# A change to a kernel

A Trainium2 kernel in raw Bass. Each change is traced through the code before it is run; then its result is given, and at the end why.

## The inputs

From the reference program:

~~~python
kernel_name = 'mk_gnn_resnorm_d2_gnn_r8_3acd85'
~~~

The reference program's inputs, by name, type and shape:

~~~text
x: float32 [12500, 32]
src: int32 [400000]
dst: int32 [400000]
edge_attr_32: float32 [400000, 32]
L0_gnn_W1: float32 [32, 32]
L0_gnn_att_s1: float32 [2, 16]
L0_gnn_att_d1: float32 [2, 16]
L0_gnn_b1: float32 [32]
L0_gnn_ea1: float32 [1]
L0_gnn_W2: float32 [32, 32]
L0_gnn_att_s2: float32 [2, 16]
L0_gnn_att_d2: float32 [2, 16]
L0_gnn_b2: float32 [32]
L0_gnn_W3: float32 [32, 32]
L0_gnn_att_s3: float32 [1, 32]
L0_gnn_att_d3: float32 [1, 32]
L0_gnn_b3: float32 [32]
L1_gnn_W1: float32 [96, 64]
L1_gnn_b1: float32 [64]
L1_gnn_W2: float32 [64, 32]
L1_gnn_b2: float32 [32]
~~~

## The kernel

This version passes the check below. Parts that the changes do not touch are left out, as marked.

~~~python
import concourse.bass as bass
from concourse import mybir
from contextlib import ExitStack
N_NODES, N_EDGES, F = 12500, 400000, 32
HID = 64
P = 128
NT = 98
NP = P * NT
NQ = 4
L = 512
SQ = 32
W = L // SQ
NB = 4
NI = 196 // NB
NC = 196
# ... lines 16 to 18 left out
TAILS = (352, 320)
NF = NC - len(TAILS)
FULL = NF * NQ * L
assert EP == N_EDGES and NF * L + sum(TAILS) == Q and all(0 < c <= L and c % SQ == 0 for c in TAILS)
ROW = F + 2
OW = F + 4
BIG = float(2 ** 126)
TU = 7
NU = NT // TU
TN = 14
NN = NT // TN
LEAD = L
SAMPLES = NT * 8
BLK = 7
NBLK = NT // BLK
KT = -(-(P * NBLK + SAMPLES) // P)
SLOTS = 14
assert LEAD == L
# ... lines 37 to 42 stand in the diff
def need(eng, sem, value):
    if isinstance(value, int) and value <= 0:
        return
    eng.wait_ge(sem, value)
def build(nc, I, out):
    fp32, bf16, i32 = mybir.dt.float32, mybir.dt.bfloat16, mybir.dt.int32
    ALU, ACT, AX = mybir.AluOpType, mybir.ActivationFunctionType, mybir.AxisListType
    ctx = ExitStack()
    with ctx:
        ctx.enter_context(nc.allow_non_contiguous_dma(reason="small parameter and index loads"))
        def dram(name, shape, dt):
            return nc.dram_tensor(name, shape, dt, kind="Internal").ap()
        def sb(name, shape, dt=fp32):
            return ctx.enter_context(nc.sbuf_tensor(name, shape, dt))
        def sem(name):
            return ctx.enter_context(nc.semaphore(name))
        def view(t, offset, dims, parts=P, p0=0):
            row = 1
            for n in t.shape[1:]:
                row *= n
            return bass.AP(tensor=t, offset=offset + p0 * row, ap=[[row, parts]] + dims)
        dstp = I["dst"]
        rrow = dram("rrow", (NC * NQ * L, 1), bf16)
        table = dram("table", (NP, F), fp32)
        adtable = dram("adtable", (NP, 2), fp32)
        aux = dram("aux", (EL, 2), fp32)
        tablex = dram("tablex", (NP, HID), fp32)
        adx = dram("adx", (NP, HID), fp32)
        auxx = dram("auxx", (EL, HID), fp32)
# ... lines 72 to 78 left out
        idx_all = sb("idx_all", [P, NC + NB, W], i32)
# ... lines 80 to 105 left out
        w_x = sb("w_x", [P, 4, 2, HID])
# ... lines 107 to 112 left out
        riota = view(nodebuf, 12 * L, [[1, SAMPLES]])
        first_pair = view(x1_nm, 0, [[1, SAMPLES]])
        kid = sb("kid", [P, KT])
        kid_last = sb("kid_last", [P, KT])
        row_cnt = sb("row_cnt", [P, KT])
        blk_odd = sb("blk_odd", [P, NBLK])
        j_half = sb("j_half", [P, BLK])
        miota = sb("miota", [P, P])
        rows_below = sb("rows_below", [P, NBLK])
        pair_row = sb("pair_row", [P, KT])
        pair_blk = sb("pair_blk", [P, KT])
        pair_p = sb("pair_p", [P, KT])
        pair_i = sb("pair_i", [P, KT])
        rowidx = sb("rowidx", [P, KT], i32)
        bound = sb("bound", [P, KT, BLK])
        below = sb("below", [P, KT, BLK])
        is_i = sb("is_i", [P, KT, NBLK])
        nid_half = sb("nid_half", [P, NT])
# ... lines 131 to 136 stand in the diff
        r_sb = [sb(f"r_sb{b}", [P, L]) for b in range(2)]
        adf = [sb(f"adf{b}", [P, L]) for b in range(2)]
        u_sb = sb("u_sb", [P, L])
        pc = sb("pc", [P, L])
        mb = [sb(f"mb{b}", [P, L + 1]) for b in range(2)]
        s_b = [sb(f"s_b{b}", [P, L]) for b in range(2)]
        d_b = [sb(f"d_b{b}", [P, L]) for b in range(2)]
        dm_t = sb("dm_t", [P, 2, W, SQ])
        o_sb = [sb(f"o_sb{b}", [P, W, OW]) for b in range(2)]
        gx = g
        xd_in = [sb(f"xd_in{b}", [P, W, HID]) for b in range(2)]
        xds = [[adf[b], h_sb[b]] for b in range(2)]
        pre = [pc, mb[0]]
        xe_t = [sb(f"xe_t{b}", [P, L]) for b in range(2)]
        hid = d_b
        ends = sb("ends", [P, 3, OW])
        m4 = sb("m4", [P, 4, TN, 2])
        nm = sb("nm", [P, TN, 2])
# ... lines 155 to 165 left out
        Z0 = THX0 + 2 * TN * HID
        Z1, Z2 = Z0 + TN * F, Z0 + 2 * TN * F
        assert Z2 + TN * F <= 2 * TU * L
        ng = view(nodebuf, 0, [[OW, NT], [1, OW]])
        thx = [view(nodebuf, THX0 + b * TN * HID, [[HID, TN], [1, HID]]) for b in range(2)]
        z, z2, e_sb = (view(nodebuf, at, [[F, TN], [1, F]]) for at in (Z0, Z1, Z2))
        xn = [view(xe_t[b], 0, [[F, TN], [1, F]]) for b in range(2)]
        xt = view(u_sb, 0, [[P, 4], [1, P]])
        spare = s_b + d_b + adf + [u_sb]
        row_ids = [rowbuf[:, t, :] if t < SLOTS else spare[t - SLOTS][:, :].bitcast(i32) for t in range(KT)]
        x_t = [view(g[u // 2], u % 2 * 4 * P, [[P, 4], [1, P]]) for u in range(NN)]
        sel_p = [view((xd_in + [dm_t])[t // 8], t % 8 * P, [[1, P]]) for t in range(KT)]
        sel_v = [(pc, h_sb[0], h_sb[1], r_sb[0], r_sb[1])[t // 5] for t in range(KT)]
        tdx = g + xd_in + [view(dm_t, 0, [[HID, W], [1, HID]])]
        bank = [ctx.enter_context(nc.psum_tensor(f"bank{k}", [P, 512], fp32)) for k in range(6)]
        xw = ctx.enter_context(nc.psum_tensor("xw", [P, 2, 512], fp32))
        p_r, p_ad, p_as = bank[0:2], bank[2], bank[3]
        p_hid, p_v = (bank[4], bank[5]), bank[3]
        p_xd, p_xs = xw[:, 0, :], (bank[2][:, :], xw[:, 1, :])
        p_t, p_n = bank[0], bank[1:5]
        p_start, p_next = bank[5][:, 0:NT], bank[5][0:P - 1, P:P + 2]
# ... lines 187 to 193 stand in the diff
            "d", "ph", "s", "ts", "td", "tm", "dm", "st0", "st1")}
        e_g = [[sem(f"e_g{k}{h}") for h in range(2)] for k in range(NB)]
        M = {n: sem("m_" + n) for n in (
            "ld0", "ld1", "pr", "rs", "txd", "xds", "pre", "txs", "z", "phid", "rel", "pv", "scan", "out", "st0", "st1")}
# ... lines 198 to 203 stand in the diff
            eng.sem_inc(S[which], 1)
        block = ctx.enter_context(nc.Block())
        def chunk_rows(rows, v):
            if type(v) is int and v >= NF:
                return rows[NQ * first(v):NQ * first(v + 1), :].rearrange("(p j) w -> p (j w)", p=P)
            t = rows[0:FULL, :].rearrange("(v p j) w -> v p (j w)", p=P, j=W)
            return t[v, :, :] if isinstance(v, int) else t[bass.ds(v, 1), :, :].rearrange("v p k -> (v p) k")
        def cols(v, k=None):
            v = v if k is None else v * NB + k
            return TAILS[v - NF] if type(v) is int and v >= NF else L
        def before(v, k=None):
            v = v if k is None else v * NB + k
            return cols(v - 1) if type(v) is int and v > NF else L
        def chunk_tile(t, v, w):
            row = 1
            for n in t.shape[1:]:
                row *= n
            return bass.AP(tensor=t, offset=0, ap=[[row, P], [1, cols(v) // SQ * w]])
        def quarters(rows, v):
            if type(v) is int and v >= NF:
                return rows[NQ * first(v):NQ * first(v + 1), :].rearrange("(q l) w -> q (l w)", q=NQ)
            t = rows[0:FULL, :].rearrange("(v q l) w -> v q (l w)", q=NQ, l=L)
            return t[v, :, :] if isinstance(v, int) else t[bass.ds(v, 1), :, :].rearrange("v q k -> (v q) k")
# ... lines 227 to 230 left out
        def _(eng):
# ... lines 232 to 251 left out
            for v in range(NF, NC):
# ... lines 253 to 262 left out
            def later_inputs():
                for k in range(8):
                    at = (k // 2) * Q + (k % 2) * HALF * L
                    eng.dma_start(dt_[:, k, :], bass.AP(tensor=dstp.tensor, offset=LEAD + at - 1, ap=[[L, HALF], [1, L + 1]]))\
# ... lines 267 to 271 left out
                    par(bias[l][:, :], I[f"L0_gnn_b{l + 1}"].partition_broadcast(P))
                    att_s = I[f"L0_gnn_att_s{l + 1}"]
                    for q in range(NQ):
                        par(att_col[l][q * F:(q + 1) * F, :], att_s.rearrange("a (c b) -> (a c) b", b=1))
                    if l:
                        att_d_rows(l, par)
                par(bias2[:, :], I["L1_gnn_b2"].partition_broadcast(P))
                par(ea_s[:, 0:1], I["L0_gnn_ea1"].partition_broadcast(P))
                for q in range(NQ):
                    at = slice(q * F, (q + 1) * F)
                    par(b_hid[at, :], I["L1_gnn_b1"].rearrange("(h k) -> k h", h=2))
                    par(w_hid[at, :, at], I["L1_gnn_W1"][2 * F:3 * F, :].rearrange("f (h k) -> f h k", h=2))
                    par(w_out[at, :, at], I["L1_gnn_W2"].rearrange("(h k) o -> k h o", h=2))
                    par(w_x[at, q, :, :], I["L1_gnn_W1"][0:2 * F, :].rearrange("(k f) o -> f k o", k=2))
                assert n_par[0] == N_PAR, n_par
                eng.dma_start(x_nm[:, :, :].rearrange("p t f -> p (t f)"), I["x"].rearrange("(p t) f -> p (t f)", t=NT)).then_inc(S["xload"], 16)
            def quarters_r(v):
                t = rrow.rearrange("(v q l) w -> v q (l w)", q=NQ, l=L)
# ... lines 290 to 301 stand in the diff
                n0 = step * NN
                if step:
                    if step < 4:
                        src = bass.AP(tensor=state.tensor, offset=(NQ * first(NC - 1) + TAILS[-1] - 1) * OW, ap=[[0, P], [TAILS[-1] * OW, 3], [1, OW]])
                        for b in range(2):
                            eng.wait_ge(E[f"st{b}"], done_st(step - 1))
                        eng.dma_start(ends[:, :, :], src).then_inc(D["ends"], 16)
                    else:
                        src = bass.AP(tensor=vmax.tensor, offset=(NQ * first(NC - 1) + TAILS[-1] - 1) * F, ap=[[0, P], [TAILS[-1] * F, 3], [1, F]])
                        for b in range(2):
                            eng.wait_ge(M[f"st{b}"], done_st(0))
                        eng.dma_start(ends[:, :, 0:F], src).then_inc(D["ends"], 16)
                if step == 4:
                    return
                w, w_d, h_tab, d_tab, h_src = (F, 2, table, adtable, th) if step < 3 else (HID, HID, tablex, adx, thx)
                for u in range(NN):
                    need(eng, D["tb"], n0 + u + 1)
                    tick(eng, "tickl")
                    d_src = td[:, u * TN:(u + 1) * TN, :] if step < 3 else tdx[u][:, 0:TN, :]
                    for t, k, src in ((d_tab, w_d, d_src), (h_tab, w, h_src[u % 2][:, :, :])):
                        tv = t.rearrange("(p t) c -> p (t c)", t=NT)
                        eng.dma_start(tv[:, u * k * TN:(u + 1) * k * TN], src.rearrange("p t c -> p (t c)")).then_inc(D[f"tst{u % 2}"], 16)
                if step == 0:
                    fill_aux()
                    later_inputs()
                    eng.wait_ge(S["rw"], 1)
                    for k in range(8):
                        at = (k % 2) * HALF * NQ * L + (k // 2) * L
                        n = min(HALF, NF - (k % 2) * HALF)
                        eng.dma_start(bass.AP(tensor=rrow.tensor, offset=at, ap=[[NQ * L, n], [1, L]]), rbf[0:n, k, :]).then_inc(S["rw"], 16)
                    for v, at, f, l, n in pieces:
                        eng.dma_start(bass.AP(tensor=rrow.tensor, offset=v * NQ * L + at, ap=[[NQ * L, 1], [L, NQ], [1, n]]),
                                      view(rbf, L + l, [[2 * L, NQ], [1, n]], parts=1, p0=f - HALF)).then_inc(S["rw"], 16)
                for u in range(NN):
                    eng.wait_ge(n_s[u], (step + 1) * TN * 16)
                for b in range(2):
                    eng.wait_ge(D[f"tst{b}"], TST[b][step + 1])
                t, o = (adtable, aux) if step < 3 else (adx, auxx)
                for q in range(NQ):
                    eng.dma_start(o[q * L:q * L + 1, :], t[bass.ds(head[q], 1), :]).then_inc(D["headw"], 16)
                eng.wait_ge(D["headw"], 16 * NQ * (step + 1))
            for layer in range(3):
# ... lines 344 to 369 stand in the diff
                tick(eng, "tickl")
                load_r(v, b, M[f"ld{b}"])
                eng.dma_start(chunk_tile(xd_in[b], v, HID), chunk_rows(auxx, v)).then_inc(M[f"ld{b}"], 16)
                e_ = I["edge_attr_32"]
                eng.dma_start(xe_t[b][:, :], e_[v, :, :] if isinstance(v, int) else e_[bass.ds(v, 1), :, :].rearrange("v p l -> (v p) l"))\
# ... lines 375 to 387 stand in the diff
                eng.wait_ge(D["xn"], 3 * NN + u + 1)
                a, c = u * TU, (u + 1) * TU
                rows_out = out[0:(P - 1) * NT, :].rearrange("(p t) f -> p (t f)", t=NT)
                for p0, p1 in ((0, 112), (112, P - 1)):
                    eng.dma_start(rows_out[p0:p1, a * F:c * F], x1_nm[p0:p1, a:c, :].rearrange("p t f -> p (t f)")).then_inc(D["out"], 16)
                    n_out += 16
                c = min(c, LAST_P)
                if a < c:
                    eng.dma_start(out[(P - 1) * NT + a:(P - 1) * NT + c, :].rearrange("(p t) f -> p (t f)", p=1),
                                  x1_nm[P - 1:P, a:c, :].rearrange("p t f -> p (t f)")).then_inc(D["out"], 16)
                    n_out += 16
            eng.wait_ge(D["out"], n_out)
            eng.wait_ge(S["fill"], 64)
            eng.wait_ge(S["wide"], NC // 2 * 16)
            for b in range(2):
                eng.wait_ge(M[f"st{b}"], done_st(0))
                eng.wait_ge(D[f"tst{b}"], TST[b][4])
        @block.gpsimd
        def _(eng):
# ... lines 407 to 434 left out
            def search():
                for t in range(KT):
                    eng.wait_ge(S["rowi"], t + 1)
                    eng.indirect_dma_start(row_ids[t], None, dst_rows,
                                           bass.IndirectOffsetOnAxis(ap=rowidx[:, t:t + 1], axis=0)).then_inc(q_row[t], 16)
            def gather_nodes(step):
                src, w = (state, OW) if step < 4 else (vmax, F)
                for t in range(NT):
                    eng.indirect_dma_start(ng[:, t, 0:w], None, src[:, :],
                                           bass.IndirectOffsetOnAxis(ap=last_nm[:, t:t + 1], axis=0)).then_inc(n_g[t // TU], 16)
            def scatter_nodes(step):
                for u in range(NN):
                    need(eng, D["tb"], step * NN + u + 1)
                    for t in range(TN):
                        at = u * TN + t
                        o, i_ = (aux, td[:, at, :]) if step < 3 else (auxx, tdx[u][:, t, :])
                        eng.indirect_dma_start(o[:, :], bass.IndirectOffsetOnAxis(ap=scat_nm[:, at:at + 1], axis=0),
# ... lines 452 to 461 left out
                    eng.wait_ge(S["fill"], 64)
                if step == 3:
                    eng.wait_ge(S["wide"], NC // 2 * 16)
                if step:
                    gather_nodes(step)
                if step == 4:
                    return
                scatter_nodes(step)
                for b in range(2):
                    eng.wait_ge(D[f"tst{b}"], TST[b][step + 1])
            def gather_edges(pass_, n, k, count=W):
                if pass_ == 3:
                    eng.wait_ge(n_s[k], 4 * TN * 16)
                need(eng, S["aidx"], n + 1)
                tick(eng, "tickp")
                for j in range(count):
                    o, t = (g[k][:, j // 2, (j % 2) * F:(j % 2 + 1) * F], table) if pass_ < 3 else (gx[k][:, j, :], tablex)
# ... lines 479 to 487 stand in the diff
            for b in range(2):
                eng.wait_ge(D[f"tst{b}"], TST[b][1])
            for k in range(NB):
                gather_edges(0, k, k)
            for layer in range(3):
                node(layer)
                gather_pass(layer)
# ... lines 495 to 501 stand in the diff
        @block.tensor
        def _(eng):
            eng.wait_ge(S["blk"], 7)
            def products(l):
                eng.matmul(bank[2 + l][:, 0:ROW], w_rep[l][:, :, :].rearrange("o a k -> o (a k)"), w_att[l][:, :],
                           start=True, stop=True).then_inc(S["wpe"], 1)
            eng.wait_ge(S["wrep"], 1)
            products(0)
            eng.wait_ge(S["wnode"], 1)
            for u in range(NN):
                need(eng, D["tb"], u - 1)
                if u % 2 == 0:
                    eng.wait_ge(S["x_t"], 16 * NB)
                for k in range(4):
                    w = min(4, TN - 4 * k)
                    last = eng.matmul(p_n[u % 2 * 2 + k // 2][:, (k % 2) * 4 * ROW:((k % 2) * 4 + w) * ROW], x_t[u][0:w * F, k, :],
                                      w_node[0][0:w * F, 0:w, :].rearrange("p t c -> p (t c)"), start=True, stop=True)
                last.then_inc(D["pn"], 1)
            for t in range(KT):
                eng.wait_ge(S["sel"], t + 1)
                last = eng.matmul(p_start, sel_p[t], view(sel_v[t], t % 5 * NT, [[1, NT]]), start=(t == 0), stop=(t == KT - 1))
            last.then_inc(S["acc"], 1)
            eng.wait_ge(S["start"], 1)
            eng.matmul(p_next, ident[:, 1:P], start_nm[:, 0:2], start=True, stop=True).then_inc(S["acc"], 1)
# ... lines 526 to 529 left out
            def node(step):
                for u in range(NN):
# ... lines 532 to 542 left out
                    for k in range(4):
# ... lines 544 to 547 left out
                        else:
                            o, r = p_n[k][:, 0:w * 2 * HID], w_x[0:w * F, 0:w, :, :].rearrange("p t k c -> p (t k c)")
# ... lines 550 to 553 left out
            for layer in range(3):
                if layer:
                    node(layer)
                def front(i, k):
# ... lines 558 to 561 left out
                    tick(eng, "tickt")
# ... lines 563 to 581 left out
                with eng.Fori(1, NI - 1) as i:
# ... lines 583 to 585 left out
                front(NI - 1, 0)
                source(NI - 2, NB - 1)
                for k in range(1, NB):
                    source(NI - 1, k - 1)
                    front(NI - 1, k)
                source(NI - 1, NB - 1)
            node(3)
            def front(v, b):
                need(eng, M[f"ld{b}"], (v - b) * 24 + 48)
                need(eng, M["rs"], v - 1)
                tick(eng, "tickt")
# ... lines 597 to 609 left out
            with eng.Fori(1, NC // 2 - 1) as i:
# ... lines 611 to 618 left out
        def _(eng):
            def copy(o, i):
                return eng.activation(o, i, ACT.Copy)
            eng.dma_start(idx_all[:, 0:NB, :], I["src"][:, 0:NB, :]).then_inc(S["src"], 16)
# ... lines 623 to 642 left out
            eng.wait_ge(S["src"], 16)
            for k in range(NB):
                copy(idx[k][:, :], idx_all[:, k, :]).then_inc(S["aidx"], 1)
# ... lines 646 to 648 left out
            for t in range(0, KT, 2):
                eng.wait_ge(q_row[t], 16)
                eng.wait_ge(S["bound"], 1)
                for j in range(BLK):
                    count(row_ids[t], bound[:, t, j:j + 1], below[:, t, j:j + 1], L)
            eng.dma_start(idx_all[:, NB:, :], I["src"][:, NB:, :]).then_inc(S["src"], 16)
            eng.wait_ge(S["par"], N_PAR * 16)
            eng.activation(ea_s[:, 1:2], ea_s[:, 0:1], ACT.Tanh).then_inc(S["act0"], 1)
            eng.wait_ge(S["src"], 32)
            def next_idx(v, k):
                src = idx_all[:, v + NB, :] if isinstance(v, int) else idx_all[:, bass.ds(v + NB, 1), :].rearrange("p c k -> p (c k)")
                copy(idx[k][:, :], src).then_inc(S["aidx"], 1)
            def node(step):
                for u in range(NN if step < 4 else NU):
# ... lines 663 to 676 left out
                    if step < 4:
# ... lines 678 to 687 left out
                        else:
                            for k in range(4):
                                w = min(4, TN - 4 * k)
                                copy(thx[b][:, 4 * k:4 * k + w, :], view(p_n[k], 0, [[2 * HID, w], [1, HID]]))
                                last = copy(tdx[u][:, 4 * k:4 * k + w, :], view(p_n[k], HID, [[2 * HID, w], [1, HID]]))
                        last.then_inc(D["tb"], 1)
            for layer in range(3):
# ... lines 695 to 703 left out
                def refill(i, k):
                    v = i * NB + k
                    need(eng, E["tin"], v + (layer * NC + 1))
                    tick(eng, "ticks")
# ... lines 708 to 720 left out
                def ends_in(i, k):
# ... lines 722 to 726 left out
                    copy(view(o_sb[b], F, [[2, 2], [OW, w], [1, 2]]), view(dm_t, 0, [[W * SQ, 2], [SQ, w], [16, 2]])).then_inc(E["dm"], 1)
                def ends_out(i, k):
# ... lines 729 to 732 left out
                    tick(eng, "ticks")
                    eng.dma_start(chunk_rows(state, v), chunk_tile(o_sb[b], v, OW)).then_inc(E[f"st{b}"], 16)
                slope = 0.01 if layer == 0 else 0.2
                def chunk(i, k):
                    exps(i, k)
                    if layer or type(i) is not int or i * NB + k > 0:
                        refill(i if k + 1 < NB else i + 1, (k + 1) % NB)
                    restart(i if k + 2 < NB else i + 1, (k + 2) % NB)
                    ends_in(i, k)
                    sloped(i if k + 1 < NB else i + 1, (k + 1) % NB)
                    ends_out(i, k)
# ... lines 744 to 751 left out
                for k in range(NB):
                    chunk(0, k)
                with eng.Fori(1, NI - 1) as i:
                    for k in range(NB):
                        chunk(i, k)
                for k in range(NB - 1):
                    exps(NI - 1, k)
                    ends_in(NI - 1, k)
                    ends_out(NI - 1, k)
                    refill(NI - 1, k + 1)
                    sloped(NI - 1, k + 1)
                    if k + 2 < NB:
                        restart(NI - 1, k + 2)
                exps(NI - 1, NB - 1)
                ends_in(NI - 1, NB - 1)
                ends_out(NI - 1, NB - 1)
# ... lines 768 to 778 left out
            def store(v, b):
                need(eng, M["out"], v + 1)
                tick(eng, "ticks")
                eng.dma_start(chunk_rows(vmax, v), chunk_tile(o_sb[b], v, F)).then_inc(M[f"st{b}"], 16)
            def mlp(i, k, refill=True):
                v, b = i * NB + k, k % 2
                if not isinstance(v, int) or v + 1 < NC:
                    rs(v + 1, 1 - b)
                if refill:
                    need(eng, M["txs"], v * 2 + 2)
                    next_idx(v, k)
                rel(v)
                if not isinstance(v, int) or v > 0:
                    store(v - 1, 1 - b)
            rs(0, 0)
            for k in range(NB):
                mlp(0, k)
            with eng.Fori(1, NI - 1) as i:
                for k in range(NB):
                    mlp(i, k)
            for k in range(NB):
                mlp(NI - 1, k, refill=False)
# ... lines 801 to 803 left out
        def _(eng):
# ... lines 805 to 829 left out
            def row(t):
                eng.wait_ge(S["l1"], t + 1)
                v_.tensor_scalar(rowidx[:, t:t + 1], row_cnt[:, t:t + 1], 1.0, None, ALU.max).then_inc(S["rowi"], 1)
            def rows_of_pairs(a, b):
                for t in range(a, b):
                    need(eng, S["l1"], t - 1)
                    v_.tensor_scalar(scratch(SAMPLES, t), first_pair, kid_last[:, t:t + 1], None, ALU.is_le, ALU.add,
                                     accum_out=row_cnt[:, t:t + 1]).then_inc(S["l1"], 1)
                    if t != 1:
                        row(max(t - 1, 0))
            def pairs():
                link(v_.tensor_scalar(pair_row[:, :], row_cnt[:, :], 1.0, -1.0, ALU.max, ALU.add))
                link(v_.tensor_tensor(pair_blk[:, :], kid[:, :], pair_row[:, :], ALU.subtract))
                v_.scalar_tensor_tensor(bound[:, :, :], view(pair_blk, 0, [[1, KT], [0, BLK]]), float(BLK), view(j_half, 0, [[0, KT], [1, BLK]]),
                                        ALU.mult, ALU.add).then_inc(S["bound"], 1)
# ... lines 845 to 847 left out
            def count(t):
                eng.wait_ge(q_row[t], 16)
                eng.wait_ge(S["bound"], 1)
                for j in range(BLK):
                    v_.tensor_scalar(scratch(L), row_ids[t], bound[:, t, j:j + 1], None, ALU.is_lt, ALU.add,
                                     accum_out=below[:, t, j:j + 1]).then_inc(S["cntv"], 1)
                    eng.wait_ge(S["cntv"], t // 2 * BLK + j + 1)
            def place(t):
                v_.tensor_scalar(sel_p[t], miota[:, :], pair_p[:, t:t + 1], None, ALU.is_equal)
                v_.tensor_tensor(view(sel_v[t], t % 5 * NT, [[BLK, NBLK], [1, BLK]]), view(is_i, t * NBLK, [[1, NBLK], [0, BLK]]),
                                 view(below, t * BLK, [[0, NBLK], [1, BLK]]), ALU.mult).then_inc(S["sel"], 1)
# ... lines 859 to 870 left out
            eng.wait_ge(S["wpe"], 1)
# ... lines 872 to 876 left out
            for t in range(1, KT + 1, 2):
# ... lines 878 to 880 left out
                tick(eng, "ticks2")
# ... lines 882 to 887 left out
            eng.wait_ge(S["acc"], 1)
# ... lines 889 to 892 left out
            eng.wait_ge(S["acc"], 2)
            link(v_.tensor_copy(end_nm[0:P - 1, NT - 1:NT], bank[5][0:P - 1, P:P + 1]))
            def row_of(o, e):
# ... lines 896 to 903 left out
                link(v_.tensor_scalar(w_, tmp_c[:, :], float(NF), float(TAILS[0] - L), ALU.is_ge, ALU.mult))
                link(v_.tensor_scalar(tmp_c[:, :], tmp_c[:, :], float(NF), float((NQ - 1) * L), ALU.min, ALU.mult))
                for k in range(1, len(TAILS)):
                    link(v_.tensor_scalar(past[:, :], x_, float(first(NF + k)), None, ALU.is_ge))
# ... lines 908 to 941 left out
            eng.wait_ge(S["wpe"], 3)
# ... lines 943 to 968 left out
            def node_tile(step, u):
# ... lines 970 to 976 left out
                tick(eng, "ticks2")
# ... lines 978 to 1026 left out
                if step == 4:
                    lk(v_.tensor_tensor(zt, ng[:, at:at + T, 0:F], view(bias2, 0, [[0, T], [1, F]]), ALU.add))
                    lk(v_.tensor_tensor(zt, zt, view(hasb_nm, at, [[1, T], [0, F]]), ALU.min))
                    lk(v_.tensor_tensor(zt, zt, et, ALU.max))
                lk(v_.tensor_tensor(zt, zt, x_in[:, at:at + T, :], ALU.add))
                lk(v_.tensor_reduce(row2[:, 0:T], zt, AX.X, ALU.add))
                lk(v_.scalar_tensor_tensor(zt, view(row2, 0, [[1, T], [0, F]]), -1.0 / F, zt, ALU.mult, ALU.add))
                lk(v_.tensor_tensor(z2t, zt, zt, ALU.mult))
                v_.tensor_reduce(row1[:, 0:T], z2t, AX.X, ALU.add).then_inc(D["var"], 1)
                need(eng, D["std"], (step - 3) * NN + u + 1)
                lk(v_.reciprocal(row2[:, 0:T], std[:, 0:T]))
                if step == 3:
                    lk(v_.tensor_tensor(xn[b], zt, view(row2, 0, [[1, T], [0, F]]), ALU.mult))
                    v_.tensor_copy(x1_nm[:, at:at + T, :], xn[b]).then_inc(D["xn"], 1)
                else:
                    v_.tensor_tensor(x1_nm[:, at:at + T, :], zt, view(row2, 0, [[1, T], [0, F]]), ALU.mult).then_inc(D["xn"], 1)
            per_node()
            for layer in range(3):
# ... lines 1045 to 1061 stand in the diff
                    v_.tensor_tensor_scan(adf[b][:, 0:c], r_sb[b][:, 0:c], p_ad[:, 0:c], adf[1 - b][:, e - 1:e], ALU.min, ALU.max).then_inc(E["adf"], 1)
                def logits(i, k):
                    b = k % 2
                    c = cols(i, k)
                    n = i * NB + (layer * NC + k)
                    need(eng, E["pas"], n + 1)
                    need(eng, E["adf"], n + 1)
                    need(eng, E["s"], n)
                    v_.tensor_tensor(xw[:, 0, 0:c], adf[b][:, 0:c], p_as[:, 0:c], ALU.add).then_inc(E["u"], 1)
                    e = before(i, k)
                    v_.tensor_copy(mb[b][:, 0:1], mb[1 - b][:, e:e + 1]).then_inc(E["mbc"], 1)
                    need(eng, E["u2"], n + 1)
                    v_.tensor_tensor(xw[:, 0, 0:c], u_sb[:, 0:c], xw[:, 0, 0:c], ALU.max).then_inc(E["lm"], 1)
                    need(eng, E["lm"], n + 1)
                    need(eng, E["mbc"], n + 1)
                    v_.tensor_tensor_scan(mb[b][:, 1:c + 1], r_sb[b][:, 0:c], xw[:, 0, 0:c], mb[b][:, 0:1], ALU.min, ALU.max).then_inc(E["mb"], 1)
                    need(eng, E["mb"], n + 1)
                    v_.tensor_tensor(xw[:, 1, 0:c], mb[b][:, 0:c], p_r[b][:, 0:c], ALU.min).then_inc(E["mn"], 1)
                    need(eng, E["mn"], n + 1)
                    v_.tensor_tensor(xw[:, :, 0:c], xw[:, :, 0:c], view(mb[b], 1, [[0, 2], [1, c]]), ALU.subtract).then_inc(E["dif"], 1)
                def sums(i, k):
                    v, b = i * NB + k, k % 2
                    c, w, e = cols(i, k), cols(i, k) // SQ, before(i, k)
                    n = v + layer * NC
                    need(eng, E["exp"], n * 2 + 2)
                    v_.tensor_tensor_scan(d_b[b][:, 0:c], pc[:, 0:c], xw[:, 0, 0:c], d_b[1 - b][:, e - 1:e], ALU.mult, ALU.add).then_inc(E["d"], 1)
                    need(eng, E["d"], n + 1)
                    v_.tensor_tensor(xw[:, 0, 0:c], xw[:, 0, 0:c], h_sb[b][:, 0:c], ALU.mult).then_inc(E["ph"], 1)
                    need(eng, E["ph"], n + 1)
                    v_.tensor_tensor_scan(s_b[b][:, 0:c], pc[:, 0:c], xw[:, 0, 0:c], s_b[1 - b][:, e - 1:e], ALU.mult, ALU.add).then_inc(E["s"], 1)
                    need(eng, E["dm"], n)
                    v_.transpose(dm_t[:, 0, 0:w, :], view(d_b[b], 0, [[1, w], [w, SQ]])).then_inc(E["td"], 1)
                    v_.transpose(dm_t[:, 1, 0:w, :], view(mb[b], 1, [[1, w], [w, SQ]])).then_inc(E["tm"], 1)
# ... lines 1095 to 1103 stand in the diff
                    turn(0, 1)
# ... lines 1105 to 1113 stand in the diff
                    lead(NI - 1, k + 1)
                logits(NI - 1, NB - 1)
                sums(NI - 1, NB - 1)
            eng.wait_ge(E["ts"], 3 * NC)
            eng.wait_ge(E["tm"], 3 * NC)
            node(3)
            def rows(v, b):
                c, w = cols(v), cols(v) // SQ
                need(eng, M[f"ld{b}"], (v - b) * 24 + 48)
                for h in range(2):
                    need(eng, M["xds"], v * 2 + h)
                    v_.transpose(view(xw, 0, [[1, w], [w, SQ]]), xd_in[b][:, 0:w, h * F:(h + 1) * F]).then_inc(M["txd"], 1)
                    if h == 0:
                        need(eng, M["rs"], v + 1)
                        need(eng, M["pre"], v * 2)
                    need(eng, M["txd"], v * 2 + (h + 1))
                    v_.tensor_tensor_scan(xds[b][h][:, 0:c], r_sb[b][:, 0:c], p_xd[:, 0:c], xds[1 - b][h][:, before(v) - 1:before(v)], ALU.min, ALU.max).then_inc(M["xds"], 1)
                for h in range(2):
                    need(eng, M["phid"], v * 2 + (h + 1))
# ... lines 1133 to 1143 stand in the diff
                    v_.transpose(o, gx[k][:, 0:w, h * F:(h + 1) * F]).then_inc(M["txs"], 1)
                for h in range(2):
                    need(eng, M["txs"], v * 2 + (h + 1))
                    need(eng, M["pre"], v * 2 + (h + 1))
                    v_.tensor_tensor(p_xs[h][:, 0:c], pre[h][:, 0:c], p_xs[h][:, 0:c], ALU.add).then_inc(M["z"], 1)
                if more:
                    rows(v + 1, 1 - b)
                need(eng, M["pv"], v + 1)
                v_.tensor_tensor_scan(s_b[b][:, 0:c], r_sb[b][:, 0:c], p_v[:, 0:c], s_b[1 - b][:, before(v) - 1:before(v)], ALU.min, ALU.max).then_inc(M["scan"], 1)
                need(eng, M["scan"], v + 1)
                need(eng, M[f"st{b}"], (v - b) * 8)
                v_.transpose(view(o_sb[b], 0, [[F, w], [1, SQ]]), view(s_b[b], 0, [[1, w], [w, SQ]])).then_inc(M["out"], 1)
# ... lines 1156 to 1164 stand in the diff
_INS = ["x", "src", "dst", "edge_attr_32"] + [f"L0_gnn_{n}{l}" for l in (1, 2, 3) for n in ("W", "att_s", "att_d", "b")] \
    + ["L0_gnn_ea1", "L1_gnn_W1", "L1_gnn_b1", "L1_gnn_W2", "L1_gnn_b2"]
def kernel(**inputs):
    import numpy as np
    import concourse.bacc as _bacc
    from concourse import mybir as _mybir
    from concourse.bass_utils import run_bass_kernel_spmd as _run
    nc = _bacc.Bacc("TRN2", target_bir_lowering=False, num_devices=1)
    def pad(a, rows, fill):
        return np.concatenate([a, np.full((rows - len(a),) + a.shape[1:], fill, a.dtype)])
    laid = {name: np.asarray(inputs[name]) for name in _INS}
    laid["x"] = pad(laid["x"], NP, 0)
    x_t = np.zeros((NB, P, 8 * P), laid["x"].dtype)
    for u in range(NN):
        for k in range(4):
            w = min(4, TN - 4 * k)
            at = u * TN + 4 * k
            x_t[u // 2, 0:w * F, (u % 2 * 4 + k) * P:(u % 2 * 4 + k + 1) * P] = \
# ... lines 1183 to 1186 left out
    def by_chunk(a, order):
        a = a.reshape((NQ, Q) + a.shape[1:])
        full = order(a[:, :NF * L].reshape((NQ, NF, L) + a.shape[2:]))
        return full, [order(a[:, None, first(v):first(v + 1)]) for v in range(NF, NC)]
# ... lines 1191 to 1197 left out
    full, tails = by_chunk(laid["src"], src_order)
    laid["src"] = np.concatenate([full] + [widened(a, W) for a in tails] + [full[:, :NB]], axis=1)
# ... lines 1200 to 1210 left out
~~~

## The check

Each version is built for the chip and then run in the instruction-level simulator with its race detector on. The run must end, and the outputs must be finite and agree with the reference within bounds. A version can fail by a data race, a semaphore race, a deadlock, NaN or inf, wrong values, a read of memory that it has not written, or a refusal by the build. The simulator fills memory that was never written with NaN and refuses most reads of bytes that still belong to an earlier tile.

## Change 1, to the kernel above

~~~diff
--- before.py
+++ after.py
@@ -37,6 +37,11 @@
 LAST_P = (N_NODES - (P - 1) * NT)
 LN_EPS = 1e-5
 HALF = NC // 2
+SPAN = 16
+AHEAD = 2
+NG = (NF - AHEAD - 1) // SPAN
+PER = P // SPAN
+assert NI - 1 == NG + 1 << 2 and SPAN % NB == 0 and AHEAD < NB
 ROUND = float(3 * 2 ** 22)
 def first(v):
     return min(v, NF) * L + sum(TAILS[:max(0, v - NF)])
@@ -131,6 +136,7 @@
         sign_sum = sb("sign_sum", [P, NT])
         idx = [sb(f"idx{k}", [P, W], i32) for k in range(NB)]
         g = [sb(f"g{k}", [P, W, HID]) for k in range(NB)]
+        row_g = [sb(f"row_g{b}", [P, HID]) for b in range(2)]
         ad = [sb(f"ad{b}", [NQ, L, 2]) for b in range(2)]
         h_sb = [sb(f"h_sb{b}", [P, L]) for b in range(2)]
         r_in = [sb(f"r_in{b}", [NQ, L], bf16) for b in range(2)]
@@ -187,7 +193,7 @@
         S = {n: sem("q_" + n) for n in (
             "scat", "const", "zero", "par", "blk", "wide", "fill", "src", "tiles", "dve", "rw", "d0", "act0",
             "xload", "x_t", "par0", "wrep", "wnode", "tickp", "samples", "sums", "ticks", "tickt", "aidx",
-            "l1", "rowi", "bound", "cntv", "sel", "acc", "start", "wpe", "ticks2", "tickl")}
+            "l1", "rowi", "bound", "cntv", "sel", "acc", "start", "wpe", "ticks2", "tickl", "col")}
         q_row = [sem(f"q_row{k}") for k in range(KT)]
         E = {n: sem("e_" + n) for n in (
             "ld0", "ld1", "pr", "rs", "pad", "tin", "adf", "pas", "u", "u2", "lm", "mbc", "mb", "mn", "dif", "exp",
@@ -198,6 +204,7 @@
         D = {n: sem("n_" + n) for n in (
             "ends", "dif", "exp", "zmin", "zexp", "var", "std", "xn", "pt", "xt", "pn",
             "tb", "tst0", "tst1", "chain", "headw", "out")}
+        r_g = [sem(f"r_g{k}") for k in range(4)]
         n_g = [sem(f"n_g{u}") for u in range(NU)]
         n_s = [sem(f"n_s{u}") for u in range(NN)]
         def tick(eng, which):
@@ -290,12 +297,44 @@
                 return t[v, :, 0:cols(v)] if isinstance(v, int) else t[bass.ds(v, 1), :, :].rearrange("v q k -> (v q) k")
             def load_r(v, b, s):
                 eng.dma_start(r_in[b][:, 0:cols(v)], quarters_r(v)).then_inc(s, 16)
+            def fetch(pass_, d, t):
+                tab, w = (table, F) if pass_ < 3 else (tablex, HID)
+                b, t = t // SPAN, t % SPAN
+                span = d * 2 + b
+                n = pass_ * NC + AHEAD
+                if t == 0 and (type(span) is not int or 0 < span <= NG):
+                    eng.wait_ge(r_g[pass_], span * (P * 16))
+                    need(eng, S["aidx"], span * SPAN + (n + 1))
+                    tick(eng, "tickl")
+                    o = g[AHEAD][:, W // 2 - 1, F:2 * F] if pass_ < 3 else gx[AHEAD][:, W - 1, :]
+                    eng.dma_start(o, row_g[1 - b][:, 0:w]).then_inc(S["col"], 16)
+                if type(span) is int and span >= NG:
+                    return
+                if t == 0:
+                    need(eng, S["aidx"], span * SPAN + (n - SPAN + NB + 1) if type(span) is not int or span > 1 else 0)
+                    tick(eng, "tickl")
+                for p in range(t * PER, (t + 1) * PER):
+                    at = span * SPAN + (SPAN + AHEAD)
+                    eng.reg_load(src_row, idx_all[p:p + 1, at, W - 1:W] if type(at) is int else idx_all[p:p + 1, bass.ds(at, 1), W - 1:W].rearrange("p c k -> p (c k)"))
+                    eng.dma_start(row_g[b][p:p + 1, 0:w], tab[bass.ds(eng.snap(src_row), 1), :]).then_inc(r_g[pass_], 16)
+            def in_turn(step):
+                n = (NC - AHEAD) // (2 * SPAN)
+                def spans(d):
+                    for t in range(2 * SPAN):
+                        step(d * (2 * SPAN) + (AHEAD + t), t, d)
+                spans(0)
+                with eng.Fori(1, n - 1) as d:
+                    spans(d)
+                spans(n - 1)
+                for t in range(NC - AHEAD - n * 2 * SPAN):
+                    step(n * 2 * SPAN + AHEAD + t, t, n)
             def load_gat(layer, v, b):
                 n = layer * NC + v
                 need(eng, E["pad"], n - 1)
                 tick(eng, "tickl")
                 eng.dma_start(ad[b][:, 0:cols(v), :].rearrange("q e h -> q (e h)"), quarters(aux, v)).then_inc(E[f"ld{b}"], 16)
                 load_r(v, b, E[f"ld{b}"])
+            src_row = eng.alloc_register("src_row")
             head = [eng.value_load(dstp.rearrange("(a b) -> a b", b=1)[LEAD + q * Q:LEAD + q * Q + 1, :], min_val=0, max_val=NP - 1) for q in range(NQ)]
             wide_v = auxx.rearrange("(p e) c -> p (e c)", p=P)
             def node(step):
@@ -344,26 +383,23 @@
                 node(layer)
                 if layer == 0:
                     eng.wait_ge(S["rw"], 1 + 16 * (8 + len(pieces)))
+                    eng.wait_ge(S["src"], 32)
                 load_gat(layer, 0, 0)
                 load_gat(layer, 1, 1)
-                def steps(v, b):
-                    if not isinstance(v, int) or v + 2 < NC:
-                        load_gat(layer, v + 2, b)
                 def fill_x(i):
                     if layer == 0:
                         w, total = 2112, EL * HID // P
                         assert total // w == NC // 2 - 1
                         eng.dma_start(wide_v[:, i * w:min(total, (i + 1) * w)] if isinstance(i, int) else wide_v[:, bass.ds(i * w, w)],
                                       wide[:, 0:min(w, total - i * w) if isinstance(i, int) else w]).then_inc(S["wide"], 16)
-                def both(i):
-                    steps(i * 2, 0)
-                    steps(i * 2 + 1, 1)
-                    fill_x(i)
-                both(0)
-                with eng.Fori(1, NC // 2 - 2) as i:
-                    both(i)
-                both(NC // 2 - 2)
-                both(NC // 2 - 1)
+                def step(v, t, d):
+                    load_gat(layer, v, t % 2)
+                    fetch(layer, d, t)
+                    if t % 2:
+                        fill_x(d * SPAN + t // 2)
+                in_turn(step)
+                if layer == 0:
+                    fill_x(NC // 2 - 1)
             node(3)
             def load_mlp(v, b):
                 need(eng, M["pre"], v * 2 - 2)
@@ -375,13 +411,10 @@
                    .then_inc(M[f"ld{b}"], 16)
             load_mlp(0, 0)
             load_mlp(1, 1)
-            load_mlp(2, 0)
-            load_mlp(3, 1)
-            with eng.Fori(1, NI - 1) as i:
-                for k in range(NB):
-                    load_mlp(i * NB + k, k % 2)
-            for v in range(NC - NB, NC):
-                load_mlp(v, v % 2)
+            def step_mlp(v, t, d):
+                load_mlp(v, t % 2)
+                fetch(3, d, t)
+            in_turn(step_mlp)
             node(4)
             n_out = 0
             for u in range(NU):
@@ -479,9 +512,12 @@
                     eng.indirect_dma_start(o, None, t[:, :],
                                            bass.IndirectOffsetOnAxis(ap=idx[k][:, j:j + 1], axis=0)).then_inc(e_g[k][j // (W // 2)], 16)
             def gather_pass(pass_):
-                with eng.Fori(1 if pass_ == 0 else 0, NI - 1) as i:
+                with eng.Fori(1 if pass_ == 0 else 0, SPAN // NB) as i:
                     for k in range(NB):
                         gather_edges(pass_, i * NB + (pass_ * NC + k), k)
+                with eng.Fori(1, NG + 1) as i:
+                    for k in range(SPAN):
+                        gather_edges(pass_, i * SPAN + (pass_ * NC + k), k % NB, W - 1 if k == AHEAD else W)
                 for k in range(NB):
                     gather_edges(pass_, NC - NB + (pass_ * NC + k), k, cols(NI - 1, k) // SQ)
             search()
@@ -495,7 +531,16 @@
             node(3)
             gather_pass(3)
             node(4)
-        def gathered(pass_, i, k, h):
+        def fetched(i):
+            return min(i * NB // SPAN, NG)
+        def takes_column(i):
+            return i * NB % SPAN == 0 and 0 < i * NB <= NG * SPAN
+        def gathered(pass_, i, k, h, f=0, j=0):
+            if k == AHEAD and h:
+                if type(f) is not int:
+                    return f * (SPAN // NB * (W // 2 * 16) - 16) + gathered(pass_, j, k, h)
+                return gathered(pass_, i, k, None) + (-16) * ((fetched(i) if type(i) is int else f) + pass_ * NG)
+            h = 1 if h is None else h
             last = min(W // 2, max(0, cols(NI - 1, k) // SQ - h * (W // 2))) * 16
             before = pass_ * ((NI - 1) * (W // 2 * 16) + last)
             return before + (NI - 1) * (W // 2 * 16) + last if type(i) is int and i == NI - 1 else i * (W // 2 * 16) + before + W // 2 * 16
@@ -1045,17 +1090,19 @@
                 if layer:
                     node(layer)
                 slope = 0.01 if layer == 0 else 0.2
-                def turn(i, k):
+                def turn(i, k, f=0, j=0):
                     b = k % 2
                     for h in range(2):
-                        eng.wait_ge(e_g[k][h], gathered(layer, i, k, h))
+                        eng.wait_ge(e_g[k][h], gathered(layer, i, k, h, f, j))
+                    if k == AHEAD and (takes_column(i) if type(i) is int else type(f) is not int and j == 0):
+                        eng.wait_ge(S["col"], ((fetched(i) if type(i) is int else f) + layer * NG) * 16)
                     c, w = cols(i, k), cols(i, k) // SQ
                     v_.transpose(view(h_sb[b], 0, [[1, w], [w, SQ]]), view(g[k], 0, [[F, w], [1, F]])).then_inc(E["tin"], 1)
-                def lead(i, k):
+                def lead(i, k, f=0, j=0):
                     b, c, e = k % 2, cols(i, k), before(i, k)
                     n = i * NB + (layer * NC + k)
                     if layer or type(i) is not int or i * NB + k > 1:
-                        turn(i, k)
+                        turn(i, k, f, j)
                     need(eng, E["rs"], n + 1)
                     need(eng, E["pad"], n + 1)
                     need(eng, E["adf"], n)
@@ -1095,9 +1142,9 @@
                     need(eng, E["s"], n + 1)
                     need(eng, E[f"st{b}"], (v - b) * 8 + layer * NC * 8)
                     v_.transpose(view(o_sb[b], 0, [[OW, w], [1, SQ]]), view(s_b[b], 0, [[1, w], [w, SQ]])).then_inc(E["ts"], 1)
-                def chunk(i, k):
+                def chunk(i, k, f=0, j=0):
                     logits(i, k)
-                    lead(i if k + 1 < NB else i + 1, (k + 1) % NB)
+                    lead(i if k + 1 < NB else i + 1, (k + 1) % NB, f, j)
                     sums(i, k)
                 if layer == 0:
                     turn(0, 0)
@@ -1105,9 +1152,13 @@
                 lead(0, 0)
                 for k in range(NB):
                     chunk(0, k)
-                with eng.Fori(1, NI - 1) as i:
+                with eng.Fori(1, SPAN // NB) as i:
                     for k in range(NB):
                         chunk(i, k)
+                with eng.Fori(1, NG + 1) as d:
+                    for j in range(SPAN // NB):
+                        for k in range(NB):
+                            chunk(d * (SPAN // NB) + j, k, d, j)
                 for k in range(NB - 1):
                     logits(NI - 1, k)
                     sums(NI - 1, k)
@@ -1133,11 +1184,13 @@
                     need(eng, M["xds"], v * 2 + (h + 1))
                     need(eng, M["z"], v * 2 + (h - 1))
                     v_.tensor_tensor(pre[h][:, 0:c], xds[b][h][:, 0:c], p_hid[h][:, 0:c], ALU.add).then_inc(M["pre"], 1)
-            def mlp(i, k, more=True):
+            def mlp(i, k, f=0, j=0, more=True):
                 v, b = i * NB + k, k % 2
                 c, w = cols(v), cols(v) // SQ
                 for h in range(2):
-                    eng.wait_ge(e_g[k][h], gathered(3, i, k, h))
+                    eng.wait_ge(e_g[k][h], gathered(3, i, k, h, f, j))
+                if k == AHEAD and (takes_column(i) if type(i) is int else type(f) is not int and j == 0):
+                    eng.wait_ge(S["col"], ((fetched(i) if type(i) is int else f) + 3 * NG) * 16)
                 for h in range(2):
                     need(eng, M["rel"], v * 2 + (h - 1))
                     o = view(bank[2], 0, [[1, w], [w, SQ]]) if h == 0 else view(xw, L, [[1, w], [w, SQ]])
@@ -1156,9 +1209,13 @@
             rows(0, 0)
             for k in range(NB):
                 mlp(0, k)
-            with eng.Fori(1, NI - 1) as i:
+            with eng.Fori(1, SPAN // NB) as i:
                 for k in range(NB):
                     mlp(i, k)
+            with eng.Fori(1, NG + 1) as d:
+                for j in range(SPAN // NB):
+                    for k in range(NB):
+                        mlp(d * (SPAN // NB) + j, k, d, j)
             for k in range(NB):
                 mlp(NI - 1, k, more=k < NB - 1)
             node(4)
~~~

### Trace

1. Hunks in order.
- Constants SPAN, AHEAD, NG, PER and an assert.
- New SBUF `row_g`, two of [P, 64] fp32.
- New semaphores `S["col"]` and `r_g[0..3]`.
- Sync: new `fetch` (reads `idx_all`, `table`/`tablex`; writes `row_g` and one column of `g[2]`), `in_turn`, and register `src_row`.
- Sync layer loop: waits `S["src"]` and is reshaped; `fill_x` moved. The MLP load loop is reshaped.
- Pool `gather_pass`: 15 columns for some chunks.
- `gathered`, `fetched`: thresholds of `e_g[2][1]`; `takes_column`: whether vector waits on `S["col"]`.
- Vector `turn`, `lead`, `chunk`, `mlp` and their loops: new waits and reshaped trips.

2. Constants: NF = 194, NI = 49, W = 16. NG = (194 - 3) // 16 = 11 and PER = 8. `NI - 1 == NG + 1 << 2` parses as 48 == (12 << 2), which is true. SPAN % 4 = 0 and AHEAD < 4 hold.

3. Space and semaphores. `row_g` adds 512 bytes per partition. The full SBUF total cannot be formed because many tensors are left out. Visible semaphores: 35 + 21 + 25 + 8 + 16 + 17 + 4 + 14 + 7 = 147, below the 256 on the core, of which some are reserved.

4. Which columns does Pool skip? The first loop covers chunks 0..15 (4..15 in pass 0, since 0..3 are issued earlier). The second, i = 1..11 and k = 0..15, covers 16..191 with `k % NB` as buffer. The tail covers 192..195. `k == AHEAD` gives chunks 18, 34, ..., 178: eleven chunks, column 15, buffer 2. Sync span s reads index chunk 16s + 18 for s = 0..10: the same eleven. Pass < 3 writes `g[2][:, 7, 32:64]`, which is where Pool puts j = 15; pass 3 writes `gx[2][:, 15, :]`. The sets agree.

5. Sync trips: n = 194 // 32 = 6. d = 0 gives v = 2..33, the loop d = 1..4 gives 34..161, d = 5 gives 162..193, and the rest gives 194 and 195 with d = 6. Chunks 0 and 1 are loaded beforehand. v and t share parity, so buffers match. The tail chunks get Python ints, so `cols` sees 352 and 320. `fill_x` runs 0..95, then 96 at d = 6, t = 1, then 97: 98 increments of 16, as `NC // 2 * 16` demands.

6. Who writes the bytes `fetch` reads? `idx_all` comes from two DMAs on `S["src"]`; sync waits 32, the total of both. `next_idx(v, k)` takes entry v + NB as chunk v + 4's indices, so entry c is chunk c and `at = 16s + 18` is right. `table` is complete because sync's `node` ends with waits on both `tst` semaphores. Each row goes to `row_g[b][p:p+1, 0:w]`; t = 0..15 times 8 covers partitions 0..127.

7. Is a row read before it lands? At span s, t = 0, sync waits `r_g[pass_] >= s * 2048`. Everything issued then is exactly 128 DMAs for each of s spans, at 16 each, so the wait needs the full count; the Trainium skill's DMA page says only the full increment means landed. At s = 11 (d = 5, b = 1) it waits 22528, copies, then returns. Span 12 does neither. The final wait also closes the last table reads before the next `node` rewrites the table.

8. Can the copy overwrite live data in `g[2]`? The copy at span s serves chunk 16s + 2 and waits `aidx >= pass*196 + 16s + 3`. Four initial copies, then one per refill, make that value mean chunk 16s + 2's index copy, which follows `E["tin"]` for chunk 16s - 2. For s = 1 this is chunk 18's index after chunk 14's transpose. In pass 3 the refill waits `txs` at v*2 + 2, so both halves of chunk 14 have been read. The later Pool gather of chunk 22 into the same column waits for its own `aidx`, after vector's transpose of 18, which waited on `col`. Ordered both ways.

9. Can `row_g` be overwritten while the copy reads it? Span s writes `row_g[s % 2]`; its former reader is the copy of span s - 1, serving chunk 16(s-1) + 2. The second wait is 16s + n - 16 + 5 = pass*196 + 16(s-1) + 7, the index copy of chunk 16(s-1) + 6, made only after chunk 16(s-1) + 2 was transposed, after `col`. At s = 2: chunk 22 after 18. Span 0 has no copy and span 1 is the first use of slot 1 in the pass. Across passes the last copy read slot 0 and was consumed at chunk 178; sync's next `node` waits for all stores, far behind that transpose.

10. Do the `e_g[2][1]` thresholds fit? Per chunk 128, minus 16 where skipped. Chunk 18 (d = 1, j = 0): 1*(512 - 16) + 128 = 624; Pool has delivered 5*128 - 16 = 624. Chunk 22 (j = 1): 752, again equal. d = 11, j = 3: 5456 + 512 = 5968, and 48*128 - 176 = 5968. The last chunk 194 has 11 columns, three in this half: 6144 + 48 - 176 = 6016. Pass p subtracts 16*11*p more, matching eleven skips per earlier pass. h = 0 is untouched since column 15 lies in half 1; `None` selects the unadjusted h = 1 formula.

11. The `col` waits. Loop i = 1..3 passes f = 0 as an int and skips the wait. In the d loop it is taken only at j = 0 and k = 2, with (d + 11*layer)*16. Integer 48 gives 192 > 176, so none. The copy for d + 1 cannot be issued until chunk 16d + 14 has been transposed, so two copies never share one wait. In `lead`, crossing from k = 3 passes k = 0 with the new i, so the column case is unaffected. Vector loops cover chunks 4..15, then 16..191, then the last four.

12. Is there a cycle? Vector waits `col` for chunk 18 during chunk 17. Sync issues it at v = 18, after `load_gat(18)` with `pad >= 17` (chunk 16) and `aidx >= 19` (chunk 14 transposed). Chunk 16's `pad` must already be met for vector's `lead` of 16. In pass 3, `load_mlp(18)` needs `pre >= 34`, the rows of chunk 16, issued in vector's `mlp(15)`; `aidx` needs `txs` of 14. All lie before the blocked instruction.

13. Legality. `reg_load` takes a one-element int32 from SBUF at a dynamic chunk, and `snap` turns it into a value before the register is rewritten, as the language requires. The Trainium skill does not say how sync reads SBUF into a register; nothing printed forbids it, though the builder's treatment stays a small risk. Plain same-dtype DMAs from sync are legal.

14. The riskiest new access is the sync copy into column 15 of `g[2]`; `need(eng, S["aidx"], span * SPAN + (n + 1))` closes it against the old reader and the `S["col"]` wait closes it for the new one. The counts match in every trip traced, so a pass is the forecast, with the remainder on the register load, the SBUF total and left-out uses of `gathered`.

Verdict before the run: it passes the check (chance of passing: 85 in 100).

### Result

The version passed the check. It also gave the right result on a Trainium2 chip.

## Why change 1 passed

A near version deadlocked:

~~~text
DeadlockException: Deadlock detected!
simulate(): machine quiescent with 10 timeline(s) still parked — deadlock:
  The program has branches, so an instruction said to be still to come may never run.
  Core 0: SP is stuck at I-7822 (EventSemaphore, just before kernel.py:310): r_g0 (Sem222) is 22528 and must be >= 24576. Everything found on this core that adds to it has run; SP I-7738 (DMACopy, kernel.py:319) is the last in program order.
[cut]
~~~

From that version to this one:

~~~diff
--- before.py
+++ after.py
@@ -303,5 +303,5 @@
                 span = d * 2 + b
                 n = pass_ * NC + AHEAD
-                if t == 0 and (b or type(d) is not int or d):
+                if t == 0 and (type(span) is not int or 0 < span <= NG):
                     eng.wait_ge(r_g[pass_], span * (P * 16))
                     need(eng, S["aidx"], span * SPAN + (n + 1))
~~~

The place most easily broken is the end of a pass in `fetch`. `NG` is 11, so rows are fetched for spans 0 to 10. Each span issues 128 DMAs of 16, so `r_g[pass_]` ends at 11 * 2048 = 22528. `in_turn` nevertheless takes two more steps with d = 6 for chunks 194 and 195, and at t = 0 there the span is 12.

The condition `0 < span <= NG` lets integer spans 1 to 11 wait and copy. Span 11 copies the last row set, and span 12 skips the block and returns at `span >= NG`.

The near version tested `b or type(d) is not int or d`. With d = 6 that is true, so it waited for 12 * 2048 = 24576. The message reports exactly this: `r_g0` is 22528 and must be >= 24576, with everything found that adds to it already run.

The rule comes from the code and the message: a wait must not ask for more than its increments can supply. The new column also holds. The `aidx` wait puts the copy after the old reader, the `col` wait puts the new reader after the copy, and eleven skipped columns match the `-16` terms of `gathered`.

The trace in hindsight. The forecast was right. Step 7 decided it: span 11 waits for 22528, and "Span 12 does neither", which is the exact point where the near version stopped. Steps 8 to 11 close the overwrites and the counts. 

Step 8 rests partly on left-out lines of `refill`, and step 12 on the left-out code that raises `pad`. Step 3 could not form the SBUF total, and step 13 left the register load as a small risk. The build and the check settle that space and the load are accepted, and the separate chip run gave the right result with them.

To carry over. When a software pipeline fetches one span ahead and a remainder loop follows the last span, evaluate the wait guard at every remainder index and compare its threshold with the total that the issued DMAs can supply.
